# A change to a kernel

A Trainium2 kernel in raw Bass for eight cores. Each change is traced through the code before it is run; then its result is given, and at the end why.

## The inputs

From the reference program:

~~~python
kernel_name = 'mk_seq_postln_d1_jaxref_1024_094fe8'
~~~

The reference program's inputs, by name, type and shape, before any split over the cores:

~~~text
L0_attn_x: float32 [16, 2048, 1024]
L0_attn_in_proj_w: float32 [1024, 4096]
L0_attn_conv_w: float32 [2048, 1, 4]
L0_attn_conv_b: float32 [2048]
L0_attn_x_proj_w: float32 [2048, 96]
L0_attn_dt_proj_w: float32 [64, 2048]
L0_attn_dt_proj_b: float32 [2048]
L0_attn_A_log: float32 [2048, 16]
L0_attn_D: float32 [2048]
L0_attn_out_proj_w: float32 [2048, 1024]
L0_attn_fg_w: float32 [1024, 1024]
L0_attn_fg_b: float32 [1024]
L0_ffn_Wg: float32 [1024, 8]
L0_ffn_bg: float32 [8]
L0_ffn_We: float32 [1024, 1024]
L0_ffn_be: float32 [1024]
~~~

## The kernel

This version passes the check below. Parts that the changes do not touch are left out, as marked.

~~~python
import numpy as np
from contextlib import ExitStack
import concourse.bass as bass
import concourse.mybir as mybir
from concourse.ap import AP as RawAP
from concourse.bass_utils import run_bass_kernel_spmd
F32 = mybir.dt.float32
BF16 = mybir.dt.bfloat16
AF = mybir.ActivationFunctionType
ALU = mybir.AluOpType
D = 1024
DI = 2048
S = 2048
N = 16
DTR = 64
BLOC = 2
CS = 512
SH = 1024
NCORE = 8
NDC = DI // 128
NMC = D // 128
EPS = 1e-5
NIT = BLOC * (S // CS)
NG = 4
GN = N // NG
SEG = SH + 1
NSEG = BLOC * (S // SH)
NU = NSEG * NDC
def bcast(src_ap, parts, n):
    return RawAP(src_ap.tensor, src_ap.offset, [[0, parts], [1, n]])
def ap3(t, offset, dims):
    base = t[:, :]
    return RawAP(base.tensor, base.offset + offset, dims)
def wait(eng, sem, value):
    if value > 0:
        eng.wait_ge(sem, value)
class Chain:
    def __init__(self, eng, sem):
        self.eng, self.sem, self.n = eng, sem, 0
    def mark(self, ins):
        ins.then_inc(self.sem, 1)
        self.n += 1
    def settle(self):
        self.eng.wait_ge(self.sem, self.n)
def stage_c_order(k):
# ... lines 46 to 48 left out
    last = ["s0", "s1", "s2", "out"] if 2 <= k else []
# ... lines 50 to 57 left out
def build_nc():
    nc = bass.Bass("TRN2", target_bir_lowering=False)
    x_fm = nc.dram_tensor("x_fm", [BLOC, D, S], F32, kind="ExternalInput").ap()
    w_in = nc.dram_tensor("w_in", [D, 2 * DI], F32, kind="ExternalInput").ap()
    w_xp = nc.dram_tensor("w_xp", [DI, 96], F32, kind="ExternalInput").ap()
    w_dt = nc.dram_tensor("w_dt", [DTR, DI], F32, kind="ExternalInput").ap()
    w_out = nc.dram_tensor("w_out", [DI, D], F32, kind="ExternalInput").ap()
    w_fg = nc.dram_tensor("w_fg", [D, D], F32, kind="ExternalInput").ap()
    w_wg = nc.dram_tensor("w_wg", [D, 8], F32, kind="ExternalInput").ap()
    w_we = nc.dram_tensor("w_we", [D, D], F32, kind="ExternalInput").ap()
    conv_w = nc.dram_tensor("conv_w", [DI, 4], F32, kind="ExternalInput").ap()
    conv_b = nc.dram_tensor("conv_b", [DI], F32, kind="ExternalInput").ap()
    dt_b = nc.dram_tensor("dt_b", [DI], F32, kind="ExternalInput").ap()
    a_log = nc.dram_tensor("a_log", [DI, N], F32, kind="ExternalInput").ap()
    d_vec = nc.dram_tensor("d_vec", [DI], F32, kind="ExternalInput").ap()
    fg_b = nc.dram_tensor("fg_b", [D], F32, kind="ExternalInput").ap()
    bg = nc.dram_tensor("bg", [8], F32, kind="ExternalInput").ap()
    be = nc.dram_tensor("be", [D], F32, kind="ExternalInput").ap()
    out_fm = nc.dram_tensor("out_fm", [BLOC, D, S], F32,
                            kind="ExternalOutput").ap()
    u_hbm = nc.dram_tensor("u_hbm", [BLOC, NDC, 128, S], BF16, kind="Internal").ap()
    z_hbm = nc.dram_tensor("z_hbm", [BLOC, NDC, 128, S], BF16, kind="Internal").ap()
    y_hbm = nc.dram_tensor("y_hbm", [BLOC, NDC, 128, S], BF16, kind="Internal").ap()
    xdblb_hbm = nc.dram_tensor("xdblb_hbm", [32, BLOC * S], BF16, kind="Internal").ap()
    ident_hbm = nc.dram_tensor("ident_hbm", [128, 128], BF16, kind="Internal").ap()
    with ExitStack() as top:
        block = top.enter_context(nc.Block())
        def sem(name):
            return top.enter_context(nc.semaphore(name))
        def sb(name, shape, dt=F32, stack=top):
            return stack.enter_context(nc.sbuf_tensor(name, shape, dt))
        def ps(name, shape, stack=top):
            return stack.enter_context(nc.psum_tensor(name, shape, F32))
        warena = sb("warena", [128, 32832], BF16)
# ... lines 92 to 95 left out
        ident = sb("ident", [128, 128], BF16)
        ab = ExitStack()
        wxp = sb("wxp", [128, NDC * 96], BF16, ab)
        wdt = sb("wdt", [64, DI], BF16, ab)
        xdbl_b = sb("xdbl_b", [96, BLOC * S], BF16, ab)
        acol = sb("acol", [128, NDC * N], F32, ab)
        cw = sb("cw", [128, NDC * 4], F32, ab)
        cb = sb("cb", [128, NDC], F32, ab)
        dtbc = sb("dtbc", [128, NDC], F32, ab)
        dcol = sb("dcol", [128, NDC], F32, ab)
        hstate = sb("hstate", [128, NDC * N], F32, ab)
        def w_in_ap(kc, mc):
            return warena[:, kc * 4096 + mc * 128:kc * 4096 + (mc + 1) * 128]
        def w_out_ap(dc, mc):
            return warena[:, dc * 1024 + mc * 128:dc * 1024 + (mc + 1) * 128]
        def w_fg_ap(kc, mc):
            return warena[:, 16384 + kc * 1024 + mc * 128:
                          16384 + kc * 1024 + (mc + 1) * 128]
        def w_we_ap(kc, mc):
            return warena[:, 24576 + kc * 1024 + mc * 128:
                          24576 + kc * 1024 + (mc + 1) * 128]
        def w_wg_ap(kc):
            return warena[:, 32768 + kc * 8:32768 + (kc + 1) * 8]
        sa = ExitStack()
        wstage = sb("wstage", [128, 4096], F32, sa)
# ... lines 121 to 123 left out
        xs = [sb(f"xs{i}", [128, 8 * CS], F32, sa) for i in range(2)]
        xbb = [sb(f"xb{i}", [128, 8 * CS], BF16, sa) for i in range(2)]
# ... lines 126 to 130 left out
        xdbl = sb("xdbl", [96, BLOC * S], F32, sa)
        psA = [ps(f"psA{i}", [128, CS], sa) for i in range(4)]
        psX = ps("psX", [96, CS], sa)
        sa.close()
        st = ExitStack()
        dabg = [sb(f"dabg{i}", [128, GN * SEG], F32, st) for i in range(2)]
        dubg = sb("dubg", [128, GN * SEG], BF16, st)
        hbg = [sb(f"hbg{i}", [128, GN * SEG], BF16, st) for i in range(2)]
        prodg = [sb(f"prodg{i}", [128, GN * SH], BF16, st) for i in range(2)]
        dt32 = [sb(f"dt32{i}", [128, SH], F32, st) for i in range(2)]
        rawb = sb("rawb", [128, SH], F32, st)
        tmpb = sb("tmpb", [128, SH], F32, st)
        dub16 = [sb(f"dub16{i}", [128, SH], BF16, st) for i in range(2)]
        u_sb = [sb(f"usb{i}", [128, SH], BF16, st) for i in range(2)]
        z_sb = [sb(f"zsb{i}", [128, SH], BF16, st) for i in range(2)]
        y32 = sb("y32", [128, SH], F32, st)
        ybf = [sb(f"ybf{i}", [128, SH], BF16, st) for i in range(2)]
        psD = ps("psD", [128, SH], st)
        psY = ps("psY", [128, SH], st)
        st.close()
# ... lines 151 to 185 left out
        s_idld = sem("s_idld")
# ... lines 187 to 189 left out
        s_wdt = sem("s_wdt")
        s_vec = sem("s_vec")
# ... lines 192 to 203 left out
        s_xdbl = sem("s_xdbl")
        s_xdb = sem("s_xdb")
        s_bcst = sem("s_bcst")
        s_bc = sem("s_bc")
        s_uz = [sem("s_uz0"), sem("s_uz1")]
        s_dtmm = sem("s_dtmm")
        s_raw = sem("s_raw")
        s_min = sem("s_min")
        s_sp = sem("s_sp")
        s_dt = sem("s_dt")
        s_da = sem("s_da")
        s_scan = sem("s_scan")
        s_prod = sem("s_prod")
        s_ymm = sem("s_ymm")
        s_yd = sem("s_yd")
        s_y = sem("s_y")
        s_yst = [sem("s_yst0"), sem("s_yst1")]
        s_zero = sem("s_zero")
# ... lines 222 to 251 left out
        NST = 2 * NIT
        def sp_program(e):
# ... lines 254 to 257 left out
            e.dma_start(out=diag, in_=onebf[:, :],
                        allow_slow_non_contiguous=True).then_inc(s_iddg, 16)
            e.wait_ge(s_iddg, 16)
            e.dma_start(out=ident[:, :], in_=ident_hbm).then_inc(s_idld, 16)
            for kc in range(8):
                wait(e, s_wcast, kc)
# ... lines 264 to 268 left out
            e.wait_ge(s_wcast, 8)
            e.dma_start(out=wstage[0:64, 0:DI], in_=w_dt).then_inc(s_wdt, 16)
            for dc in range(NDC):
                d0, d1 = dc * 128, (dc + 1) * 128
                e.dma_start(out=alst[:, dc * 16:(dc + 1) * 16],
                            in_=a_log[d0:d1, :]).then_inc(s_vec, 16)
                e.dma_start(out=cw[:, dc * 4:(dc + 1) * 4],
                            in_=conv_w[d0:d1, :]).then_inc(s_vec, 16)
                e.dma_start(out=cb[:, dc:dc + 1],
                            in_=conv_b[d0:d1].unsqueeze(1)).then_inc(s_vec, 16)
                e.dma_start(out=dtbc[:, dc:dc + 1],
                            in_=dt_b[d0:d1].unsqueeze(1)).then_inc(s_vec, 16)
                e.dma_start(out=dcol[:, dc:dc + 1],
                            in_=d_vec[d0:d1].unsqueeze(1)).then_inc(s_vec, 16)
            for mc in range(NMC):
                m0, m1 = mc * 128, (mc + 1) * 128
                e.dma_start(out=fgbc[:, mc:mc + 1],
                            in_=fg_b[m0:m1].unsqueeze(1)).then_inc(s_vec2, 16)
                e.dma_start(out=bec[:, mc:mc + 1],
                            in_=be[m0:m1].unsqueeze(1)).then_inc(s_vec2, 16)
            e.dma_start(out=bgrep[:, :],
                        in_=bcast(bg.unsqueeze(0), 128, 8)).then_inc(s_vec2, 16)
            def load_x(it):
                b, sc = divmod(it, S // CS)
                par = it % 2
                xsb = xs[par][:, :]
                xfb = x_fm[b, :, sc * CS:sc * CS + CS]
                wait(e, s_xb, it - 1)
                e.dma_start(
                    out=RawAP(xsb.tensor, xsb.offset,
                              [[8 * CS, 128], [CS, 8], [1, CS]]),
                    in_=RawAP(xfb.tensor, xfb.offset,
                              [[S, 128], [128 * S, 8], [1, CS]])
                ).then_inc(s_x[par], 16)
# ... lines 303 to 328 left out
            e.wait_ge(s_xdb, 1)
            e.dma_start(out=xdblb_hbm[:, :], in_=xdbl_b[64:96, :]).then_inc(s_bcst, 16)
            e.wait_ge(s_bcst, 16)
            e.wait_ge(s_ust, 64 * NIT)
            e.wait_ge(s_zst, 64 * NIT)
            wab = warena[:, :]
            for seg in range(NSEG):
                b, sh = divmod(seg, S // SH)
                h0 = sh * SH
                col0 = b * S + h0
                e.wait_ge(s_in, 32 * NIT)
                wait(e, s_prod, NG * NDC * seg)
                for grp in range(4):
                    r0 = grp * 8
                    xh = xdblb_hbm[r0, col0:col0 + SH]
                    e.dma_start(
                        out=RawAP(wab.tensor, wab.offset + r0 * SH,
# ... lines 346 to 348 left out
                    ).then_inc(s_bc, 16)
                def load_uz(g):
                    dc, p = g % NDC, g % 2
                    wait(e, s_y, g - 1)
                    e.dma_start(out=u_sb[p][:, :],
                                in_=u_hbm[b, dc, :, h0:h0 + SH]).then_inc(s_uz[p], 16)
                    e.dma_start(out=z_sb[p][:, :],
                                in_=z_hbm[b, dc, :, h0:h0 + SH]).then_inc(s_uz[p], 16)
                load_uz(seg * NDC)
                for dc in range(NDC):
# ... lines 359 to 361 left out
                    e.wait_ge(s_y, g + 1)
                    e.dma_start(out=y_hbm[b, dc, :, h0:h0 + SH],
                                in_=ybf[g % 2][:, :]).then_inc(s_yst[g % 2], 16)
            for p in range(2):
                e.wait_ge(s_yst[p], 16 * (NU // 2))
            n = 0
            for dc in range(NDC):
# ... lines 369 to 418 left out
        def pe_program(e):
            for it in range(NIT):
# ... lines 421 to 423 left out
                for mc in range(32):
# ... lines 425 to 427 left out
                    if mc < 4 or mc >= 20:
                        wait(e, s_z, 16 * it + (mc - 19 if mc >= 20 else 0))
                    for kc in range(8):
                        mm = e.matmul(psA[mc % 4][:, :], w_in_ap(kc, mc),
                                      xbb[par][:, kc * CS:(kc + 1) * CS],
                                      start=(kc == 0), stop=(kc == 7))
                    mm.then_inc(s_in, 1)
                e.wait_ge(s_u, 16 * (it + 1))
                e.wait_ge(s_dvew, 1)
                wait(e, s_xdbl, it)
                for dc in range(NDC):
                    mm = e.matmul(psX[:, :], wxp[:, dc * 96:(dc + 1) * 96],
                                  ub[:, dc * CS:(dc + 1) * CS],
                                  start=(dc == 0), stop=(dc == NDC - 1))
                mm.then_inc(s_xp, 1)
            e.wait_ge(s_xdb, 1)
            e.wait_ge(s_z, 16 * NIT)
            e.wait_ge(s_idld, 16)
            def glue(g):
                seg, dc = divmod(g, NDC)
                col0 = seg * SH
                wait(e, s_raw, g)
                for hh in (0, 512):
                    mm = e.matmul(psD[:, hh:hh + 512],
                                  wdt[:, dc * 128:(dc + 1) * 128],
                                  xdbl_b[0:64, col0 + hh:col0 + hh + 512],
                                  start=True, stop=True)
                mm.then_inc(s_dtmm, 1)
            for seg in range(NSEG):
                glue(seg * NDC)
                for dc in range(NDC):
                    g = seg * NDC + dc
                    if dc + 1 < NDC:
                        glue(g + 1)
                    wait(e, s_yd, g)
                    for q in range(NG):
                        e.wait_ge(s_prod, g * NG + q + 1)
                        for j in range(GN):
                            for hh in (0, 512):
                                mm = e.matmul(psY[:, hh:hh + 512], ident[:, :],
                                              prodg[q % 2][:, j * SH + hh:
                                                           j * SH + hh + 512],
                                              start=(q == 0 and j == 0),
                                              stop=(q == NG - 1 and j == GN - 1))
                        mm.then_inc(s_ymm, 1)
            e.wait_ge(s_y, NU)
            e.wait_ge(s_k, 3)
            e.wait_ge(s_wc, NDC + 2 * NMC)
            pb = 0
            nstat = 0
            for k in range(NIT + 2):
                for kind, it, what in stage_c_order(k):
# ... lines 480 to 502 left out
                    elif what == "s0":
                        L = ln1[par]
# ... lines 505 to 558 left out
                    elif kind == "A" and what[0] == "e":
                        for mc in (what[1], what[1] + 1):
# ... lines 561 to 567 left out
                            for kc in range(NMC):
                                mm = e.matmul(psN[pp][:, :], w_we_ap(kc, mc),
                                              xlnb[:, kc * CS:(kc + 1) * CS],
                                              start=(kc == 0), stop=(kc == NMC - 1))
                            mm.then_inc(s_mme, 1)
        def act_program(e):
            own = Chain(e, s_act)
            e.wait_ge(s_vec, 16 * 5 * NDC)
            e.activation(out=acol[:, :], in_=alst[:, :],
                         func=AF.Exp).then_inc(s_aexp, 1)
            for it in range(NIT):
                for mc in range(32):
                    e.wait_ge(s_in, it * 32 + mc + 1)
                    if mc < 16:
                        xp = mc % 2
                        wait(e, s_conv, it * 16 + mc - 1)
                        e.activation(out=xi_pad[xp][:, 3:3 + CS], in_=psA[mc % 4][:, :],
                                     func=AF.Copy).then_inc(s_xi, 1)
                        for dc in ([mc - 1] if mc >= 1 else []) + ([15] if mc == 15 else []):
                            e.wait_ge(s_conv, it * 16 + dc + 1)
# ... lines 588 to 590 left out
                            e.activation(out=ub[:, dc * CS:(dc + 1) * CS],
                                         in_=cacc[dc % 2][:, :], func=AF.Silu,
                                         bias=cb[:, dc:dc + 1]).then_inc(s_u, 1)
                    else:
                        zc = mc - 16
                        if zc == 0:
                            wait(e, s_zst, 64 * it)
                        e.activation(out=z_all[:, zc * CS:(zc + 1) * CS],
                                     in_=psA[mc % 4][:, :],
                                     func=AF.Silu).then_inc(s_z, 1)
            e.wait_ge(s_xdb, 1)
            e.wait_ge(s_ust, 64 * NIT)
            e.wait_ge(s_zst, 64 * NIT)
            e.wait_ge(s_bcst, 16)
            e.wait_ge(s_zero, 2)
            def glue(g):
                dc = g % NDC
                e.wait_ge(s_dtmm, g + 1)
                wait(e, s_dt, g)
                e.activation(out=rawb[:, :], in_=psD[:, :], func=AF.Identity,
                             bias=dtbc[:, dc:dc + 1]).then_inc(s_raw, 1)
                e.wait_ge(s_min, g + 1)
                own.mark(e.activation(out=tmpb[:, :], in_=tmpb[:, :], func=AF.Exp))
                own.settle()
                e.activation(out=tmpb[:, :], in_=tmpb[:, :], func=AF.Ln,
                             bias=1.0).then_inc(s_sp, 1)
            def decays(g):
                dc, p = g % NDC, g % 2
                e.wait_ge(s_dt, g + 1)
                for q in range(NG):
                    wait(e, s_scan, g * NG + q - 1)
                    for j in range(GN):
                        n = q * GN + j
                        a = e.activation(
                            out=dabg[q % 2][:, j * SEG + 1:j * SEG + 1 + SH],
                            in_=dt32[p][:, :], func=AF.Exp,
                            scale=acol[:, dc * 16 + n:dc * 16 + n + 1])
                    a.then_inc(s_da, 1)
            for seg in range(NSEG):
                glue(seg * NDC)
                for dc in range(NDC):
                    g = seg * NDC + dc
                    if dc + 1 < NDC:
                        glue(g + 1)
                    decays(g)
            e.wait_ge(s_y, NU)
            e.wait_ge(s_vec2, 16 * (2 * NMC + 1))
            nstat = 0
            for k in range(NIT + 2):
                for kind, it, what in stage_c_order(k):
                    par = it % 2
                    if kind == "F" and what != "load":
# ... lines 643 to 646 left out
                        e.activation(out=fgb2[:, mh * CS:(mh + 1) * CS],
                                     in_=psF[pp][:, :], func=AF.Sigmoid,
                                     bias=fgbc[:, mc:mc + 1]).then_inc(s_fgm, 1)
                        e.activation(out=nfb[:, mh * CS:(mh + 1) * CS],
                                     in_=psN[pp][:, :],
# ... lines 652 to 665 left out
                    elif what == "sm1":
                        e.wait_ge(s_lg, it + 1)
                        e.activation(out=lgt[:, :], in_=lgt[:, :],
                                     func=AF.Exp).then_inc(s_ex, 1)
        def dve_program(e):
            own = Chain(e, s_dve)
            e.memset(ones32[:, :], 1.0).then_inc(s_const, 1)
            e.memset(ident[:, :], 0.0).then_inc(s_const, 1)
            e.memset(onebf[:, :], 1.0).then_inc(s_const, 1)
            for kc in range(8):
                e.wait_ge(s_win, 16 * (kc + 1))
                e.tensor_copy(warena[:, kc * 4096:(kc + 1) * 4096],
                              wstage[:, :]).then_inc(s_wcast, 1)
            e.wait_ge(s_wxp, 16 * NDC)
            e.tensor_copy(wxp[:, :], vstage[:, :]).then_inc(s_dvew, 1)
            e.wait_ge(s_wdt, 16)
            own.mark(e.tensor_copy(wdt[:, :], wstage[0:64, 0:DI]))
# ... lines 683 to 685 left out
            e.wait_ge(s_vec, 16 * 5 * NDC)
            for it in range(NIT):
# ... lines 688 to 694 left out
                e.tensor_copy(xbb[par][:, :], xs[par][:, :]).then_inc(s_xb, 1)
# ... lines 696 to 717 left out
                e.tensor_copy(xdbl[:, it * CS:(it + 1) * CS],
                              psX[:, :]).then_inc(s_xdbl, 1)
            e.wait_ge(s_xdbl, NIT)
            e.tensor_copy(xdbl_b[:, :], xdbl[:, :]).then_inc(s_xdb, 1)
            e.wait_ge(s_bcst, 16)
            e.wait_ge(s_ust, 64 * NIT)
            e.wait_ge(s_zst, 64 * NIT)
            e.memset(dabg[0][:, :], 0.0).then_inc(s_zero, 1)
            e.memset(dabg[1][:, :], 0.0).then_inc(s_zero, 1)
            def glue(g):
                p = g % 2
                e.wait_ge(s_raw, g + 1)
                e.tensor_scalar(tmpb[:, :], rawb[:, :], 30.0, None,
                                ALU.min).then_inc(s_min, 1)
                e.wait_ge(s_sp, g + 1)
                e.tensor_max(dt32[p][:, :], tmpb[:, :], rawb[:, :]).then_inc(s_dt, 1)
                e.wait_ge(s_uz[p], 32 * (g // 2 + 1))
                e.wait_ge(s_dt, g + 1)
                own.mark(e.tensor_tensor(dub16[p][:, :], dt32[p][:, :], u_sb[p][:, :],
                                         ALU.mult))
            def group(g, q):
                seg, dc = divmod(g, NDC)
                sh = seg % (S // SH)
                i, n0, gp, p = g * NG + q, q * GN, q % 2, g % 2
                icols = ap3(dubg, 0, [[GN * SEG, 128], [SEG, GN], [1, 1]])
                hcols = hstate[:, dc * 16 + n0:dc * 16 + n0 + GN]
                if sh == 0:
                    own.mark(e.memset(icols, 0.0))
                else:
                    own.mark(e.tensor_copy(icols, hcols))
                own.settle()
                own.mark(e.tensor_tensor(
                    ap3(dubg, 1, [[GN * SEG, 128], [SEG, GN], [1, SH]]),
                    ap3(dub16[p], 0, [[SH, 128], [0, GN], [1, SH]]),
                    ap3(warena, n0 * SH, [[32832, 128], [SH, GN], [1, SH]]),
                    ALU.mult))
                own.settle()
                e.wait_ge(s_da, i + 1)
                e.tensor_tensor_scan(hbg[gp][:, :], dabg[gp][:, :], dubg[:, :], 0.0,
                                     ALU.mult, ALU.add).then_inc(s_scan, 1)
                e.wait_ge(s_scan, i + 1)
                if sh == 0:
                    own.mark(e.tensor_copy(
                        hcols, ap3(hbg[gp], SH, [[GN * SEG, 128], [SEG, GN], [1, 1]])))
                    own.settle()
                wait(e, s_ymm, i - 1)
                e.tensor_tensor(
                    ap3(prodg[gp], 0, [[GN * SH, 128], [SH, GN], [1, SH]]),
                    ap3(hbg[gp], 1, [[GN * SEG, 128], [SEG, GN], [1, SH]]),
                    ap3(warena, 16384 + n0 * SH, [[32832, 128], [SH, GN], [1, SH]]),
                    ALU.mult).then_inc(s_prod, 1)
            for seg in range(NSEG):
                e.wait_ge(s_bc, 64 * (seg + 1))
                glue(seg * NDC)
                for dc in range(NDC):
                    g = seg * NDC + dc
                    p = g % 2
                    if dc + 1 < NDC:
                        glue(g + 1)
                    own.settle()
                    for q in range(NG):
                        group(g, q)
                    e.wait_ge(s_ymm, NG * (g + 1))
                    e.scalar_tensor_tensor(y32[:, :], u_sb[p][:, :],
                                           dcol[:, dc:dc + 1], psY[:, :],
                                           ALU.mult, ALU.add).then_inc(s_yd, 1)
                    e.wait_ge(s_yd, g + 1)
                    wait(e, s_yst[p], 16 * (g // 2))
                    e.tensor_tensor(ybf[p][:, :], y32[:, :], z_sb[p][:, :],
                                    ALU.mult).then_inc(s_y, 1)
            for p in range(2):
                e.wait_ge(s_yst[p], 16 * (NU // 2))
            e.wait_ge(s_ymm, NG * NU)
            e.wait_ge(s_da, NG * NU)
# ... lines 792 to 812 left out
            for k in range(NIT + 2):
                for kind, it, what in stage_c_order(k):
                    par = it % 2
                    L = ln1[par]
# ... lines 817 to 921 left out
_NC_CACHE = []
# ... lines 923 to 941 left out
        dt_b=np.ascontiguousarray(L0_attn_dt_proj_b, dtype=np.float32),
# ... lines 943 to 946 left out
        be=np.ascontiguousarray(L0_ffn_be, dtype=np.float32),
# ... lines 948 to 959 left out
~~~

## The check

Each version is built for the chip and then run in the instruction-level simulator with its race detector on. The run must end, and the outputs must be finite and agree with the reference within bounds. A version can fail by a data race, a semaphore race, a deadlock, NaN or inf, wrong values, a read of memory that it has not written, or a refusal by the build. The simulator fills memory that was never written with NaN and refuses most reads of bytes that still belong to an earlier tile.

## Change 1, to the kernel above

~~~diff
--- before.py
+++ after.py
@@ -23,9 +23,13 @@
 NIT = BLOC * (S // CS)
 NG = 4
 GN = N // NG
-SEG = SH + 1
+NTB = SH // 128
 NSEG = BLOC * (S // SH)
 NU = NSEG * NDC
+PPU = 4
+BTD = 1
+LAG = 6
+FIN = 8
 def bcast(src_ap, parts, n):
     return RawAP(src_ap.tensor, src_ap.offset, [[0, parts], [1, n]])
 def ap3(t, offset, dims):
@@ -96,12 +100,13 @@
         ident = sb("ident", [128, 128], BF16)
         ab = ExitStack()
         wxp = sb("wxp", [128, NDC * 96], BF16, ab)
-        wdt = sb("wdt", [64, DI], BF16, ab)
+        wdt = sb("wdt", [DTR + 2, DI], BF16, ab)
+        dtx = sb("dtx", [DTR + 2, BLOC * S], BF16, ab)
         xdbl_b = sb("xdbl_b", [96, BLOC * S], BF16, ab)
+        diagd = sb("diagd", [128, NDC * 256], BF16, ab)
         acol = sb("acol", [128, NDC * N], F32, ab)
         cw = sb("cw", [128, NDC * 4], F32, ab)
         cb = sb("cb", [128, NDC], F32, ab)
-        dtbc = sb("dtbc", [128, NDC], F32, ab)
         dcol = sb("dcol", [128, NDC], F32, ab)
         hstate = sb("hstate", [128, NDC * N], F32, ab)
         def w_in_ap(kc, mc):
@@ -121,6 +126,8 @@
         vstage = sb("vstage", [128, NDC * 96], F32, sa)
         alst = sb("alst", [128, NDC * N], F32, sa)
         onebf = sb("onebf", [128, 1], BF16, sa)
+        dhi = sb("dhi", [128, NDC], BF16, sa)
+        dlo = sb("dlo", [128, NDC], BF16, sa)
         xs = [sb(f"xs{i}", [128, 8 * CS], F32, sa) for i in range(2)]
         xbb = [sb(f"xb{i}", [128, 8 * CS], BF16, sa) for i in range(2)]
         ub = sb("ub0", [128, NDC * CS], BF16, sa)
@@ -128,25 +135,24 @@
         xi_pad = [sb(f"xi_pad{i}", [128, CS + 3], BF16, sa) for i in range(2)]
         cacc = [sb(f"cacc{i}", [128, CS], BF16, sa) for i in range(2)]
         tailsb = sb("tailsb", [128, NDC * 3], BF16, sa)
-        xdbl = sb("xdbl", [96, BLOC * S], F32, sa)
         psA = [ps(f"psA{i}", [128, CS], sa) for i in range(4)]
         psX = ps("psX", [96, CS], sa)
         sa.close()
         st = ExitStack()
-        dabg = [sb(f"dabg{i}", [128, GN * SEG], F32, st) for i in range(2)]
-        dubg = sb("dubg", [128, GN * SEG], BF16, st)
-        hbg = [sb(f"hbg{i}", [128, GN * SEG], BF16, st) for i in range(2)]
-        prodg = [sb(f"prodg{i}", [128, GN * SH], BF16, st) for i in range(2)]
+        da = [sb(f"da{i}", [128, SH], F32, st) for i in range(3)]
+        bt = sb("bt", [128, NTB * N], BF16, st)
+        hb = [sb(f"hb{i}", [128, GN * SH], BF16, st) for i in range(2)]
+        prod = [sb(f"prod{i}", [128, GN * SH], BF16, st) for i in range(2)]
         dt32 = [sb(f"dt32{i}", [128, SH], F32, st) for i in range(2)]
-        rawb = sb("rawb", [128, SH], F32, st)
-        tmpb = sb("tmpb", [128, SH], F32, st)
-        dub16 = [sb(f"dub16{i}", [128, SH], BF16, st) for i in range(2)]
+        spx = sb("spx", [128, SH], F32, st)
+        du = sb("du", [128, SH], BF16, st)
+        dut = [sb(f"dut{i}", [128, NTB * 128], BF16, st) for i in range(2)]
         u_sb = [sb(f"usb{i}", [128, SH], BF16, st) for i in range(2)]
         z_sb = [sb(f"zsb{i}", [128, SH], BF16, st) for i in range(2)]
-        y32 = sb("y32", [128, SH], F32, st)
         ybf = [sb(f"ybf{i}", [128, SH], BF16, st) for i in range(2)]
         psD = ps("psD", [128, SH], st)
         psY = ps("psY", [128, SH], st)
+        psb = [ps(f"psb{i}", [128, SH], st) for i in range(2)]
         st.close()
         ab.close()
         sc_ = ExitStack()
@@ -202,23 +208,28 @@
         s_zst = sem("s_zst")
         s_xp = sem("s_xp")
         s_xdbl = sem("s_xdbl")
-        s_xdb = sem("s_xdb")
         s_bcst = sem("s_bcst")
-        s_bc = sem("s_bc")
+        s_dtlo = sem("s_dtlo")
+        s_lo = sem("s_lo")
+        s_diagd = sem("s_diagd")
+        s_bt = sem("s_bt")
+        s_crep = sem("s_crep")
+        s_diag = sem("s_diag")
         s_uz = [sem("s_uz0"), sem("s_uz1")]
         s_dtmm = sem("s_dtmm")
-        s_raw = sem("s_raw")
-        s_min = sem("s_min")
         s_sp = sem("s_sp")
         s_dt = sem("s_dt")
+        s_du = sem("s_du")
+        s_dut = [sem("s_dut0"), sem("s_dut1")]
+        s_bmm = sem("s_bmm")
         s_da = sem("s_da")
         s_scan = sem("s_scan")
+        s_hst = sem("s_hst")
         s_prod = sem("s_prod")
         s_ymm = sem("s_ymm")
-        s_yd = sem("s_yd")
+        s_ygrp = sem("s_ygrp")
         s_y = sem("s_y")
         s_yst = [sem("s_yst0"), sem("s_yst1")]
-        s_zero = sem("s_zero")
         s_wl = sem("s_wl")
         s_wc = sem("s_wc")
         s_k = sem("s_k")
@@ -268,6 +279,9 @@
                             in_=w_xp[dc * 128:(dc + 1) * 128, :]).then_inc(s_wxp, 16)
             e.wait_ge(s_wcast, 8)
             e.dma_start(out=wstage[0:64, 0:DI], in_=w_dt).then_inc(s_wdt, 16)
+            e.dma_start(out=wstage[64:65, 0:DI], in_=dt_b.unsqueeze(0)).then_inc(s_wdt, 16)
+            e.wait_ge(s_dtlo, 1)
+            e.dma_start(out=wdt[65:66, :], in_=xbb[1][64:65, 0:DI]).then_inc(s_lo, 16)
             for dc in range(NDC):
                 d0, d1 = dc * 128, (dc + 1) * 128
                 e.dma_start(out=alst[:, dc * 16:(dc + 1) * 16],
@@ -276,8 +290,6 @@
                             in_=conv_w[d0:d1, :]).then_inc(s_vec, 16)
                 e.dma_start(out=cb[:, dc:dc + 1],
                             in_=conv_b[d0:d1].unsqueeze(1)).then_inc(s_vec, 16)
-                e.dma_start(out=dtbc[:, dc:dc + 1],
-                            in_=dt_b[d0:d1].unsqueeze(1)).then_inc(s_vec, 16)
                 e.dma_start(out=dcol[:, dc:dc + 1],
                             in_=d_vec[d0:d1].unsqueeze(1)).then_inc(s_vec, 16)
             for mc in range(NMC):
@@ -326,7 +338,7 @@
                         in_=RawAP(zab.tensor, zab.offset + d0 * CS,
                                   [[NDC * CS, 128], [CS, 4], [1, CS]])
                     ).then_inc(s_zst, 16)
-            e.wait_ge(s_xdb, 1)
+            e.wait_ge(s_xdbl, NIT)
             e.dma_start(out=xdblb_hbm[:, :], in_=xdbl_b[64:96, :]).then_inc(s_bcst, 16)
             e.wait_ge(s_bcst, 16)
             e.wait_ge(s_ust, 64 * NIT)
@@ -337,16 +349,19 @@
                 h0 = sh * SH
                 col0 = b * S + h0
                 e.wait_ge(s_in, 32 * NIT)
-                wait(e, s_prod, NG * NDC * seg)
-                for grp in range(4):
-                    r0 = grp * 8
-                    xh = xdblb_hbm[r0, col0:col0 + SH]
+                wait(e, s_diag, 4 * seg)
+                e.dma_start_transpose(
+                    out=ap3(bt, 0, [[NTB * N, 128], [N, NTB], [1, N]]),
+                    in_=xdblb_hbm[0:N, col0:col0 + SH]).then_inc(s_bt, 16)
+                wait(e, s_prod, PPU * NDC * seg)
+                for grp in range(2):
+                    xh = xdblb_hbm[N + 8 * grp, col0:col0 + SH]
                     e.dma_start(
-                        out=RawAP(wab.tensor, wab.offset + r0 * SH,
+                        out=RawAP(wab.tensor, wab.offset + 16384 + grp * 8 * SH,
                                   [[32832, 128], [SH, 8], [1, SH]]),
                         in_=RawAP(xh.tensor, xh.offset,
                                   [[0, 128], [BLOC * S, 8], [1, SH]])
-                    ).then_inc(s_bc, 16)
+                    ).then_inc(s_crep, 16)
                 def load_uz(g):
                     dc, p = g % NDC, g % 2
                     wait(e, s_y, g - 1)
@@ -354,14 +369,25 @@
                                 in_=u_hbm[b, dc, :, h0:h0 + SH]).then_inc(s_uz[p], 16)
                     e.dma_start(out=z_sb[p][:, :],
                                 in_=z_hbm[b, dc, :, h0:h0 + SH]).then_inc(s_uz[p], 16)
+                def store_y(g):
+                    e.wait_ge(s_y, g + 1)
+                    e.dma_start(out=y_hbm[b, g % NDC, :, h0:h0 + SH],
+                                in_=ybf[g % 2][:, :]).then_inc(s_yst[g % 2], 16)
+                def turn_du(g):
+                    p = g % 2
+                    e.wait_ge(s_du, g + 1)
+                    wait(e, s_bmm, N * (g - 1))
+                    e.dma_start_transpose(
+                        out=ap3(dut[p], 0, [[NTB * 128, 128], [128, NTB], [1, 128]]),
+                        in_=du[:, :]).then_inc(s_dut[p], 16)
                 load_uz(seg * NDC)
+                turn_du(seg * NDC)
                 for dc in range(NDC):
                     g = seg * NDC + dc
                     if dc + 1 < NDC:
                         load_uz(g + 1)
-                    e.wait_ge(s_y, g + 1)
-                    e.dma_start(out=y_hbm[b, dc, :, h0:h0 + SH],
-                                in_=ybf[g % 2][:, :]).then_inc(s_yst[g % 2], 16)
+                        turn_du(g + 1)
+                    store_y(g)
             for p in range(2):
                 e.wait_ge(s_yst[p], 16 * (NU // 2))
             n = 0
@@ -440,36 +466,68 @@
                                   ub[:, dc * CS:(dc + 1) * CS],
                                   start=(dc == 0), stop=(dc == NDC - 1))
                 mm.then_inc(s_xp, 1)
-            e.wait_ge(s_xdb, 1)
+            e.wait_ge(s_xdbl, NIT)
             e.wait_ge(s_z, 16 * NIT)
             e.wait_ge(s_idld, 16)
+            e.wait_ge(s_lo, 16)
+            e.wait_ge(s_diagd, 2)
             def glue(g):
                 seg, dc = divmod(g, NDC)
                 col0 = seg * SH
-                wait(e, s_raw, g)
+                wait(e, s_dt, g)
                 for hh in (0, 512):
                     mm = e.matmul(psD[:, hh:hh + 512],
                                   wdt[:, dc * 128:(dc + 1) * 128],
-                                  xdbl_b[0:64, col0 + hh:col0 + hh + 512],
+                                  dtx[:, col0 + hh:col0 + hh + 512],
                                   start=True, stop=True)
                 mm.then_inc(s_dtmm, 1)
+            def drive(i):
+                g, n = divmod(i, N)
+                seg = g // NDC
+                if n == 0:
+                    e.wait_ge(s_dut[g % 2], 16 * (g // 2 + 1))
+                if n % 4 == 0 and g % NDC == 0:
+                    e.wait_ge(s_diag, 4 * seg + n // 4 + 1)
+                wait(e, s_scan, i - 1)
+                for tb in range(NTB):
+                    mm = e.matmul(psb[i % 2][:, tb * 128:(tb + 1) * 128],
+                                  dut[g % 2][:, tb * 128:(tb + 1) * 128],
+                                  warena[:, (n * NTB + tb) * 128:(n * NTB + tb + 1) * 128],
+                                  start=True, stop=True)
+                mm.then_inc(s_bmm, 1)
+            def gather(i):
+                g, n = divmod(i, N)
+                if n == 0:
+                    wait(e, s_y, g)
+                if n % GN == 0:
+                    e.wait_ge(s_prod, i // GN + 1)
+                for hh in (0, 512):
+                    mm = e.matmul(psY[:, hh:hh + 512], ident[:, :],
+                                  prod[(i // GN) % 2][:, (n % GN) * SH + hh:
+                                                      (n % GN) * SH + hh + 512],
+                                  start=(n == 0), stop=False)
+                mm.then_inc(s_ymm, 1)
+                if n == N - 1:
+                    dc = g % NDC
+                    for part in range(2):
+                        for hh in (0, 512):
+                            mm = e.matmul(psY[:, hh:hh + 512],
+                                          diagd[:, dc * 256 + part * 128:
+                                                dc * 256 + part * 128 + 128],
+                                          u_sb[g % 2][:, hh:hh + 512],
+                                          start=False, stop=(part == 1),
+                                          skip_group_check=True)
+                    mm.then_inc(s_ygrp, 1)
             for seg in range(NSEG):
+                first, last = seg * NDC * N, (seg + 1) * NDC * N
                 glue(seg * NDC)
-                for dc in range(NDC):
-                    g = seg * NDC + dc
-                    if dc + 1 < NDC:
-                        glue(g + 1)
-                    wait(e, s_yd, g)
-                    for q in range(NG):
-                        e.wait_ge(s_prod, g * NG + q + 1)
-                        for j in range(GN):
-                            for hh in (0, 512):
-                                mm = e.matmul(psY[:, hh:hh + 512], ident[:, :],
-                                              prodg[q % 2][:, j * SH + hh:
-                                                           j * SH + hh + 512],
-                                              start=(q == 0 and j == 0),
-                                              stop=(q == NG - 1 and j == GN - 1))
-                        mm.then_inc(s_ymm, 1)
+                for i in range(first, last + LAG):
+                    if i < last:
+                        if i % N == 8 and i // N + 1 < (seg + 1) * NDC:
+                            glue(i // N + 1)
+                        drive(i)
+                    if i - LAG >= first:
+                        gather(i - LAG)
             e.wait_ge(s_y, NU)
             e.wait_ge(s_k, 3)
             e.wait_ge(s_wc, NDC + 2 * NMC)
@@ -572,7 +630,7 @@
                             mm.then_inc(s_mme, 1)
         def act_program(e):
             own = Chain(e, s_act)
-            e.wait_ge(s_vec, 16 * 5 * NDC)
+            e.wait_ge(s_vec, 16 * 4 * NDC)
             e.activation(out=acol[:, :], in_=alst[:, :],
                          func=AF.Exp).then_inc(s_aexp, 1)
             for it in range(NIT):
@@ -598,41 +656,41 @@
                         e.activation(out=z_all[:, zc * CS:(zc + 1) * CS],
                                      in_=psA[mc % 4][:, :],
                                      func=AF.Silu).then_inc(s_z, 1)
-            e.wait_ge(s_xdb, 1)
+            e.wait_ge(s_xdbl, NIT)
             e.wait_ge(s_ust, 64 * NIT)
             e.wait_ge(s_zst, 64 * NIT)
             e.wait_ge(s_bcst, 16)
-            e.wait_ge(s_zero, 2)
             def glue(g):
-                dc = g % NDC
                 e.wait_ge(s_dtmm, g + 1)
                 wait(e, s_dt, g)
-                e.activation(out=rawb[:, :], in_=psD[:, :], func=AF.Identity,
-                             bias=dtbc[:, dc:dc + 1]).then_inc(s_raw, 1)
-                e.wait_ge(s_min, g + 1)
-                own.mark(e.activation(out=tmpb[:, :], in_=tmpb[:, :], func=AF.Exp))
+                own.mark(e.activation(out=spx[:, :], in_=psD[:, :], func=AF.Exp))
                 own.settle()
-                e.activation(out=tmpb[:, :], in_=tmpb[:, :], func=AF.Ln,
+                e.activation(out=spx[:, :], in_=spx[:, :], func=AF.Ln,
                              bias=1.0).then_inc(s_sp, 1)
-            def decays(g):
-                dc, p = g % NDC, g % 2
-                e.wait_ge(s_dt, g + 1)
-                for q in range(NG):
-                    wait(e, s_scan, g * NG + q - 1)
-                    for j in range(GN):
-                        n = q * GN + j
-                        a = e.activation(
-                            out=dabg[q % 2][:, j * SEG + 1:j * SEG + 1 + SH],
-                            in_=dt32[p][:, :], func=AF.Exp,
-                            scale=acol[:, dc * 16 + n:dc * 16 + n + 1])
-                    a.then_inc(s_da, 1)
             for seg in range(NSEG):
+                sh = seg % (S // SH)
                 glue(seg * NDC)
                 for dc in range(NDC):
                     g = seg * NDC + dc
-                    if dc + 1 < NDC:
-                        glue(g + 1)
-                    decays(g)
+                    e.wait_ge(s_dt, g + 1)
+                    for n in range(N):
+                        i = g * N + n
+                        wait(e, s_scan, i - 2)
+                        e.activation(out=da[i % 3][:, :], in_=dt32[g % 2][:, :],
+                                     func=AF.Exp,
+                                     scale=acol[:, dc * 16 + n:dc * 16 + n + 1]
+                                     ).then_inc(s_da, 1)
+                        if n == 8 and dc + 1 < NDC:
+                            glue(g + 1)
+                        if sh == 0 and (n % GN == 3 and n > 3 or n == N - 1):
+                            for q in ([n // GN - 1] if n < N - 1 else [2, 3]):
+                                Q = g * NG + q
+                                e.wait_ge(s_scan, Q * GN + GN)
+                                e.activation(
+                                    out=hstate[:, dc * 16 + q * GN:dc * 16 + (q + 1) * GN],
+                                    in_=ap3(hb[Q % 2], SH - 1,
+                                            [[GN * SH, 128], [SH, GN], [1, 1]]),
+                                    func=AF.Copy).then_inc(s_hst, 1)
             e.wait_ge(s_y, NU)
             e.wait_ge(s_vec2, 16 * (2 * NMC + 1))
             nstat = 0
@@ -679,11 +737,28 @@
             e.wait_ge(s_wxp, 16 * NDC)
             e.tensor_copy(wxp[:, :], vstage[:, :]).then_inc(s_dvew, 1)
             e.wait_ge(s_wdt, 16)
-            own.mark(e.tensor_copy(wdt[:, :], wstage[0:64, 0:DI]))
+            own.mark(e.tensor_copy(wdt[0:64, :], wstage[0:64, 0:DI]))
+            e.wait_ge(s_wdt, 32)
+            own.mark(e.tensor_copy(wdt[64:65, :], wstage[64:65, 0:DI]))
+            own.settle()
+            e.tensor_tensor(xbb[1][64:65, 0:DI], wstage[64:65, 0:DI], wdt[64:65, :],
+                            ALU.subtract).then_inc(s_dtlo, 1)
+            own.mark(e.memset(dtx[64:66, :], 1.0))
             e.wait_ge(s_aexp, 1)
             own.mark(e.tensor_scalar_mul(acol[:, :], acol[:, :], -1.0))
             own.settle()
-            e.wait_ge(s_vec, 16 * 5 * NDC)
+            e.wait_ge(s_vec, 16 * 4 * NDC)
+            own.mark(e.tensor_copy(dhi[:, :], dcol[:, :]))
+            own.settle()
+            own.mark(e.tensor_tensor(dlo[:, :], dcol[:, :], dhi[:, :], ALU.subtract))
+            own.settle()
+            e.wait_ge(s_idld, 16)
+            for part, half in enumerate((dhi, dlo)):
+                e.tensor_tensor(
+                    ap3(diagd, part * 128, [[NDC * 256, 128], [256, NDC], [1, 128]]),
+                    ap3(ident, 0, [[128, 128], [0, NDC], [1, 128]]),
+                    ap3(half, 0, [[NDC, 128], [1, NDC], [0, 128]]),
+                    ALU.mult).then_inc(s_diagd, 1)
             for it in range(NIT):
                 b, sc = divmod(it, S // CS)
                 s0, par = sc * CS, it % 2
@@ -692,6 +767,8 @@
                     own.settle()
                 e.wait_ge(s_x[par], 16 * (it // 2 + 1))
                 wait(e, s_in, 32 * (it - 1))
+                if it == 1:
+                    e.wait_ge(s_lo, 16)
                 e.tensor_copy(xbb[par][:, :], xs[par][:, :]).then_inc(s_xb, 1)
                 for dc in range(NDC):
                     xp = dc % 2
@@ -715,80 +792,83 @@
                             own.mark(t)
                     t.then_inc(s_conv, 1)
                 e.wait_ge(s_xp, it + 1)
-                e.tensor_copy(xdbl[:, it * CS:(it + 1) * CS],
-                              psX[:, :]).then_inc(s_xdbl, 1)
-            e.wait_ge(s_xdbl, NIT)
-            e.tensor_copy(xdbl_b[:, :], xdbl[:, :]).then_inc(s_xdb, 1)
+                e.tensor_copy(dtx[0:DTR, it * CS:(it + 1) * CS],
+                              psX[0:DTR, :])
+                e.tensor_copy(xdbl_b[DTR:96, it * CS:(it + 1) * CS],
+                              psX[DTR:96, :]).then_inc(s_xdbl, 1)
             e.wait_ge(s_bcst, 16)
             e.wait_ge(s_ust, 64 * NIT)
             e.wait_ge(s_zst, 64 * NIT)
-            e.memset(dabg[0][:, :], 0.0).then_inc(s_zero, 1)
-            e.memset(dabg[1][:, :], 0.0).then_inc(s_zero, 1)
             def glue(g):
                 p = g % 2
-                e.wait_ge(s_raw, g + 1)
-                e.tensor_scalar(tmpb[:, :], rawb[:, :], 30.0, None,
-                                ALU.min).then_inc(s_min, 1)
                 e.wait_ge(s_sp, g + 1)
-                e.tensor_max(dt32[p][:, :], tmpb[:, :], rawb[:, :]).then_inc(s_dt, 1)
+                wait(e, s_da, N * (g - 1))
+                e.scalar_tensor_tensor(dt32[p][:, :], spx[:, :], 30.0, psD[:, :],
+                                       ALU.min, ALU.max).then_inc(s_dt, 1)
                 e.wait_ge(s_uz[p], 32 * (g // 2 + 1))
+                if g > 0:
+                    e.wait_ge(s_dut[1 - p], 16 * ((g + 1) // 2))
                 e.wait_ge(s_dt, g + 1)
-                own.mark(e.tensor_tensor(dub16[p][:, :], dt32[p][:, :], u_sb[p][:, :],
-                                         ALU.mult))
-            def group(g, q):
-                seg, dc = divmod(g, NDC)
-                sh = seg % (S // SH)
-                i, n0, gp, p = g * NG + q, q * GN, q % 2, g % 2
-                icols = ap3(dubg, 0, [[GN * SEG, 128], [SEG, GN], [1, 1]])
-                hcols = hstate[:, dc * 16 + n0:dc * 16 + n0 + GN]
-                if sh == 0:
-                    own.mark(e.memset(icols, 0.0))
-                else:
-                    own.mark(e.tensor_copy(icols, hcols))
-                own.settle()
-                own.mark(e.tensor_tensor(
-                    ap3(dubg, 1, [[GN * SEG, 128], [SEG, GN], [1, SH]]),
-                    ap3(dub16[p], 0, [[SH, 128], [0, GN], [1, SH]]),
-                    ap3(warena, n0 * SH, [[32832, 128], [SH, GN], [1, SH]]),
-                    ALU.mult))
-                own.settle()
-                e.wait_ge(s_da, i + 1)
-                e.tensor_tensor_scan(hbg[gp][:, :], dabg[gp][:, :], dubg[:, :], 0.0,
-                                     ALU.mult, ALU.add).then_inc(s_scan, 1)
-                e.wait_ge(s_scan, i + 1)
-                if sh == 0:
-                    own.mark(e.tensor_copy(
-                        hcols, ap3(hbg[gp], SH, [[GN * SEG, 128], [SEG, GN], [1, 1]])))
-                    own.settle()
-                wait(e, s_ymm, i - 1)
+                e.tensor_tensor(du[:, :], dt32[p][:, :], u_sb[p][:, :],
+                                ALU.mult).then_inc(s_du, 1)
+            def finish(g):
+                p = g % 2
+                e.wait_ge(s_ygrp, g + 1)
+                wait(e, s_yst[p], 16 * (g // 2))
+                e.tensor_tensor(ybf[p][:, :], psY[:, :], z_sb[p][:, :],
+                                ALU.mult).then_inc(s_y, 1)
+            def weigh(Q):
+                n0 = (Q % NG) * GN
+                if Q % NG == 0 and Q // NG % NDC == 0:
+                    e.wait_ge(s_crep, 32 * (Q // NG // NDC + 1))
+                e.wait_ge(s_scan, (Q + 1) * GN)
+                wait(e, s_ymm, GN * (Q - 1))
                 e.tensor_tensor(
-                    ap3(prodg[gp], 0, [[GN * SH, 128], [SH, GN], [1, SH]]),
-                    ap3(hbg[gp], 1, [[GN * SEG, 128], [SEG, GN], [1, SH]]),
-                    ap3(warena, 16384 + n0 * SH, [[32832, 128], [SH, GN], [1, SH]]),
+                    prod[Q % 2][:, :], hb[Q % 2][:, :],
+                    warena[:, 16384 + n0 * SH:16384 + (n0 + GN) * SH],
                     ALU.mult).then_inc(s_prod, 1)
             for seg in range(NSEG):
-                e.wait_ge(s_bc, 64 * (seg + 1))
+                b, sh = divmod(seg, S // SH)
+                e.wait_ge(s_bt, 16 * BTD * (seg + 1))
+                wait(e, s_bmm, seg * NDC * N)
+                for q in range(NG):
+                    e.tensor_tensor(
+                        ap3(warena, q * GN * NTB * 128,
+                            [[32832, 128], [NTB * 128, GN], [128, NTB], [1, 128]]),
+                        ap3(ident, 0, [[128, 128], [0, GN], [0, NTB], [1, 128]]),
+                        ap3(bt, q * GN, [[NTB * N, 128], [1, GN], [N, NTB], [0, 128]]),
+                        ALU.mult).then_inc(s_diag, 1)
                 glue(seg * NDC)
                 for dc in range(NDC):
                     g = seg * NDC + dc
-                    p = g % 2
-                    if dc + 1 < NDC:
-                        glue(g + 1)
-                    own.settle()
-                    for q in range(NG):
-                        group(g, q)
-                    e.wait_ge(s_ymm, NG * (g + 1))
-                    e.scalar_tensor_tensor(y32[:, :], u_sb[p][:, :],
-                                           dcol[:, dc:dc + 1], psY[:, :],
-                                           ALU.mult, ALU.add).then_inc(s_yd, 1)
-                    e.wait_ge(s_yd, g + 1)
-                    wait(e, s_yst[p], 16 * (g // 2))
-                    e.tensor_tensor(ybf[p][:, :], y32[:, :], z_sb[p][:, :],
-                                    ALU.mult).then_inc(s_y, 1)
+                    if sh == 1:
+                        e.wait_ge(s_hst, (b + 1) * NDC * NG)
+                    for n in range(N):
+                        i = g * N + n
+                        Q = i // GN
+                        if n == 12 and dc + 1 < NDC:
+                            glue(g + 1)
+                        if n % GN == 0:
+                            wait(e, s_prod, Q - 1)
+                            if sh == 0:
+                                wait(e, s_hst, b * NDC * NG + dc * NG + n // GN - 1)
+                        e.wait_ge(s_bmm, i + 1)
+                        e.wait_ge(s_da, i + 1)
+                        col = dc * 16 + n
+                        e.tensor_tensor_scan(
+                            hb[Q % 2][:, (n % GN) * SH:(n % GN + 1) * SH],
+                            da[i % 3][:, :], psb[i % 2][:, :],
+                            hstate[:, col:col + 1] if sh else 0.0,
+                            ALU.mult, ALU.add).then_inc(s_scan, 1)
+                        if n % GN == GN - 1:
+                            weigh(Q)
+                        if n == FIN and dc > 0:
+                            finish(g - 1)
+                finish(seg * NDC + NDC - 1)
             for p in range(2):
                 e.wait_ge(s_yst[p], 16 * (NU // 2))
-            e.wait_ge(s_ymm, NG * NU)
-            e.wait_ge(s_da, NG * NU)
+            e.wait_ge(s_ymm, N * NU)
+            e.wait_ge(s_da, N * NU)
             n = 0
             for dc in range(NDC):
                 e.wait_ge(s_wl, 16 * (n + 1))
~~~

### Trace

1. The diff in order.
- Constants: `SEG` goes; `NTB`=8, `PPU`=4, `BTD`=1, `LAG`=6 and `FIN`=8 come.
- SBUF: `wdt` grows to 66 rows; `dtx`, `diagd`, `dhi`, `dlo` are new; `dtbc` and `xdbl` go.
- The `st` buffers become `da`×3, `bt`, `hb`×2, `prod`×2, `spx`, `du`, `dut`×2. PSUM gains `psb`×2.
- Semaphores: `s_xdb`, `s_bc`, `s_raw`, `s_min`, `s_yd`, `s_zero` go; the new ones include `s_bmm`, `s_ygrp`, `s_hst`, `s_dut`.
- SP: a bias row load, a low-part row move, transposes of `bt` and `du`, and a C replica.
- PE: `drive`, `gather` and the lagged loop.
- ACT: softplus straight from `psD`, one decay per n, and state copies.
- DVE: bias split, `diagd`, diagonals in `warena`, a scan per n, `weigh`, `finish`.

2. PSUM space. `psD`, `psY`, `psb0` and `psb1` are each [128, 1024] fp32, 4 KiB or two banks. Four times two is 8 banks, exactly full. Each matmul writes 128 or 512 columns inside one bank. In `drive` each 128-column piece has `start=True`. The Trainium skill's PSUM page says this clears bits, not data, over the bank, and nothing accumulates there, so earlier pieces survive.

3. `psY` accumulation. The `n == 0` matmul starts each 512-column half, n=1..15 add, and then two `diagd` parts add with `start=False`. No other start falls in those banks between. The sum is sum(prod) + (hi+lo)·u, as intended.

4. Bias row loads. SP issues two DMAs on `s_wdt`, rows 0:64 and row 64, with no wait between them. DVE does `e.wait_ge(s_wdt, 16)`, copies rows 0:64, and then waits for 32. Can 16 be reached by a mixture? The Trainium skill's DMA page says two DMAs in flight on one semaphore can fill a count before the first has landed. No printed line separates the two. This is a possible semaphore race, dependent on completion timing and on how same-queue DMAs are modelled.

5. The low part. `wdt[64:65]` is marked and settled before the subtract; its output in `xbb[1][64:65]` is moved by SP after `s_dtlo`. DVE reuses `xbb[1]` at it=1 only after `s_lo` 16, and PE waits for `s_lo` before reading `wdt`. Row 64 of `dtx` and row 65 are set to 1.0 by the memset. The later `psX` copies write rows 0:64, so the 66 contraction rows are all written.

6. Buffer rotation. `da[i % 3]` is written after `s_scan` ≥ i-2, so scan i-3 has finished. `psb[i % 2]` is written after `s_scan` ≥ i-1, so scan i-2 has finished. `prod[Q % 2]` waits for `s_ymm` ≥ 4(Q-1), which covers gather of Q-2. `hb` waits for `s_prod` ≥ Q-1 and, in the first half, for the state copy of Q-2. For dc=1, n=0 the state count needed is 3, which ACT issues at n=15 of dc=0 after `da` 15. All of these hold.

7. `du` and `dut`. At g=1, `glue` waits for `s_dut[0]` ≥ 16, so the transpose of g=0 has read `du`. At g=2 it waits for `s_dut[1]` ≥ 16. `turn_du(2)` waits for `s_bmm` ≥ 16, which is all drives of g=0. The u load for g=2 waits for `s_y` ≥ 1, after `finish(0)`.

8. Does the PE loop, with its lag, allow `finish` where DVE places it? PE per trip: `drive(i)`, then `gather(i - LAG)` with `LAG = 6`.
- Trip i=6: drive 6, gather 0; n=0 and g=0, so `wait(e, s_y, 0)` is skipped. `gather` needs `s_prod` ≥ 1, met when `weigh(0)` runs after scan 3. Drives 0 to 6 are already issued, so this is met.
- Trip i=10: gather 4 needs `s_prod` ≥ 2, from scan 7, with drives to 10 issued. Met.
- Trip i=16: drive 16 waits for `s_scan` ≥ 15 and `s_dut[1]` 16. DVE makes `du` for g=1 at n=12 of g=0; SP turns it. `load_uz(1)` needs no `s_y`. Met. Gather 10 follows.
- Trip i=21: drive 21, then gather 15, with n=15; the `diagd` matmuls raise `s_ygrp` to 1.
- Trip i=22: drive 22 waits for `s_scan` ≥ 21 and is issued. Then gather 16: g=1, n=0, so `wait(e, s_y, g)` demands `s_y` ≥ 1.

9. Who raises `s_y` to 1? Only `finish(g)`, through its `then_inc(s_y, 1)`. For g=0 it is called by `if n == FIN and dc > 0: finish(g - 1)`, with `FIN = 8`, inside dc=1. The other call, after the dc loop, handles dc=15 alone. So `finish(0)` comes after the scan of g=1, n=8, which is i=24.

That scan is preceded by `e.wait_ge(s_bmm, i + 1)`, which is 25. `s_bmm` is raised once per `drive`. PE stands in trip 22 having done drives 0 to 22, so `s_bmm` is at most 23.

10. The cycle by hand. DVE runs scan 22 (n=6, needs 23). At i=23 it needs `s_bmm` ≥ 24, which drive 23 alone gives. Drive 23 stands behind gather 16 on PE, gather 16 waits for `s_y` ≥ 1, and `finish(0)` stands behind scans 23 and 24 on DVE. Could TensorE pass the wait? The Trainium skill's TensorE page says only weight loads are pulled ahead while matmuls stay in program order, and an explicit wait precedes the matmul in that stream. Could another path raise `s_y`? No other line increments it, and ACT and SP only wait on it.

The cycle does not depend on timing: `s_bmm` stays at 23 and `s_y` at 0.

11. Remaining places, briefly. ACT in g=1 issues `da` up to the limit set by `s_scan` and then stops too. SP waits at `store_y(0)` for `s_y` ≥ 1. PE's `glue(2)`, at i=24, is never reached. `diagd` and the `warena` diagonals use step-0 dims in free positions only. The scan has one PSUM tensor input, as the PSUM page permits.

12. Weighing. The trace found two faults: the `s_wdt` count of 16, which depends on completions, and the PE/DVE cycle at g=1, which every schedule meets. The second ranks first. The forecast is that the run stops with PE in gather 16 waiting for `s_y` ≥ 1 and DVE at scan 23 waiting for `s_bmm` ≥ 24. A report of the `s_wdt` mixture before that point is the main alternative.

Verdict before the run: it deadlocks (chance of passing: 4 in 100).

### Result

The version failed with a semaphore race.

~~~text
SemaphoreRace: DVE (I-22557) waits for semaphore $107 s_wdt >= 16, which can be met by SP (I-84) (incremented it to 16) and also by SP (I-85) (incremented it to 32): on hardware the wait may pass after either.
~~~

## Why change 1 failed

Another version passed the same check. Against the failing version:

~~~diff
--- before.py
+++ after.py
@@ -28,8 +28,9 @@
 NU = NSEG * NDC
 PPU = 4
 BTD = 1
+SKIP = False
 LAG = 6
-FIN = 8
+FIN = LAG
 def bcast(src_ap, parts, n):
     return RawAP(src_ap.tensor, src_ap.offset, [[0, parts], [1, n]])
 def ap3(t, offset, dims):
@@ -516,7 +517,7 @@
                                                 dc * 256 + part * 128 + 128],
                                           u_sb[g % 2][:, hh:hh + 512],
                                           start=False, stop=(part == 1),
-                                          skip_group_check=True)
+                                          skip_group_check=SKIP)
                     mm.then_inc(s_ygrp, 1)
             for seg in range(NSEG):
                 first, last = seg * NDC * N, (seg + 1) * NDC * N
@@ -736,9 +737,8 @@
                               wstage[:, :]).then_inc(s_wcast, 1)
             e.wait_ge(s_wxp, 16 * NDC)
             e.tensor_copy(wxp[:, :], vstage[:, :]).then_inc(s_dvew, 1)
-            e.wait_ge(s_wdt, 16)
+            e.wait_ge(s_wdt, 32)
             own.mark(e.tensor_copy(wdt[0:64, :], wstage[0:64, 0:DI]))
-            e.wait_ge(s_wdt, 32)
             own.mark(e.tensor_copy(wdt[64:65, :], wstage[64:65, 0:DI]))
             own.settle()
             e.tensor_tensor(xbb[1][64:65, 0:DI], wstage[64:65, 0:DI], wdt[64:65, :],
~~~

The change puts two DMAs on one semaphore with no wait between them. SP issues `e.dma_start(out=wstage[0:64, 0:DI], in_=w_dt).then_inc(s_wdt, 16)` and then the new `in_=dt_b.unsqueeze(0)).then_inc(s_wdt, 16)`. DVE still runs `e.wait_ge(s_wdt, 16)` before it copies `wstage[0:64, 0:DI]`. The message states the deciding rule: the wait for 16 can be met by SP I-84, which took the count to 16, and also by I-85, which took it to 32, so on hardware it may pass after either.

The repair removes the wait for 16 and puts `e.wait_ge(s_wdt, 32)` ahead of both copies. The printed increments on `s_wdt` total 32, so that wait passes only when both transfers have landed. This cures the fault.

A chip can be harmed. The Trainium skill's DMA page says that the engines of one DMA finish independently and that two DMAs in flight on one semaphore can fill a count before the first has landed. Rows of `wdt` could then be cast from stale bytes of `wstage`, which last held input-projection weights. How often this happens was not run.

Two other edits stand in the diff. `FIN = LAG` answers the separate deadlock that the trace counted by hand and that the message does not name; whether `SKIP = False` bears on passing, no run shows.

The trace in hindsight. Step 4 found the fault and quoted its wait, so the error in the forecast is in step 12, which ranked it second. It called the race dependent on completions and the cycle certain. The assumption was that a race needs an unlucky schedule to be reported. The detector objects to what nothing orders, and the `s_wdt` wait stands in DVE's setup, before its `for it in range(NIT)` loop, whereas the cycle needs g=1 of the scan phase. That order is visible in the printed code.

The cycle of steps 8 to 10 holds on a recount, though no run shows it. Gather 16 sits in trip 22 and needs `s_y` ≥ 1, while `finish(0)` at n=8 follows scan 24, which needs `s_bmm` ≥ 25, and PE stands at 23. The passing version does not have it: with `FIN = LAG` the finish follows scan 22, which needs 23.

Step 11 is wrong about ACT: in that cycle `s_scan` reaches 23, which would allow `da` 25, but after `da` 24 (n=8 of g=1) ACT enters `glue(2)` and stops at `e.wait_ge(s_dtmm, g + 1)`, which needs 3, because PE never reaches its own `glue(2)`. Step 6 counted state copies only at dc=1, n=0.

To carry over. When a second DMA is added to a semaphore that already has a waiter, check that every wait on it asks for the full total, or is ordered before the second DMA's increment, or counts only increments that are ordered before that one. Rank such a race by where its wait stands in the program, not by how likely the bad timing is.
